# A change to a kernel

A Trainium2 kernel in Tile for eight cores. Each change is traced through the code before it is run; then its result is given, and at the end why.

## The inputs

From the reference program:

~~~python
kernel_name = 'mk_prb_d1_jaxref_r4_b4c94a'
~~~

The reference program's inputs, by name, type and shape, before any split over the cores:

~~~text
L0_attn_x: bfloat16 [4, 2048, 256]
L0_attn_Wq: bfloat16 [256, 256]
L0_attn_bq: bfloat16 [256]
L0_attn_Wk: bfloat16 [256, 256]
L0_attn_bk: bfloat16 [256]
L0_attn_Wv: bfloat16 [256, 256]
L0_attn_bv: bfloat16 [256]
L0_attn_Wp: bfloat16 [256, 256]
L0_attn_bp: bfloat16 [256]
L0_attn_bias_table: bfloat16 [499, 16]
L0_attn_temperature: bfloat16 [1]
L0_ffn_w1: bfloat16 [1024, 256]
L0_ffn_b1: bfloat16 [1024]
L0_ffn_w2: bfloat16 [256, 1024]
L0_ffn_b2: bfloat16 [256]
~~~

## The kernel

This version passes the check below.

~~~python
import numpy as np
import ml_dtypes
import concourse.bass as bass
import concourse.tile as tile
from concourse import mybir
from contextlib import ExitStack
FP = mybir.dt.float32
BF = mybir.dt.bfloat16
ALU = mybir.AluOpType
ACTF = mybir.ActivationFunctionType
AX = mybir.AxisListType
ET = mybir.EngineType
NTOK = 2048
EMB = 256
NH = 16
NHG = 4
NT = 16
WLEN = 768
SLOTS = 3
QB = [(0, 512), (512, 256), (768, 128), (896, 128)]
KORD = [0, 1, 2, 3, 4, 5, 8, 9, 10, 11, 12, 13, 6, 7, 14, 15]
BIAS = {(6, 0): 1, (7, 0): 0, (7, 1): 1, (14, 0): 3, (15, 0): 2, (15, 1): 3}
def input_shard_spec():
    return {"L0_attn_x": (("core_a", "core_b"), None, None)}
def kernel(tc, ins, outs):
    nc = tc.nc
    out = outs[0]
    pid = nc.partition_id()
    half = pid % 2
    ident_np = np.eye(128, dtype=np.float32).astype(ml_dtypes.bfloat16)
    ident_d = nc.inline_tensor(ident_np, name="ident_c")
    flip_d = nc.inline_tensor(np.ascontiguousarray(ident_np[::-1]), name="flip_c")
    scr = nc.dram_tensor("bias_scr", [NH, WLEN], BF)
    scr2 = nc.dram_tensor("bias_scr2", [NH, 512], BF)
    with ExitStack() as st:
        con = st.enter_context(tc.sbuf_pool(name="con", bufs=1))
        wk = st.enter_context(tc.sbuf_pool(name="wk", bufs=2))
        pp = st.enter_context(tc.sbuf_pool(name="pp", bufs=5))
        w1p = st.enter_context(tc.sbuf_pool(name="w1p", bufs=1))
        dr = st.enter_context(tc.tile_pool(name="dr", bufs=1, space=bass.MemoryType.DRAM))
        ps_s = st.enter_context(tc.psum_pool(name="ps_s", bufs=2))
        ps_a = st.enter_context(tc.psum_pool(name="ps_a", bufs=1))
        ps_m = st.enter_context(tc.psum_pool(name="ps_m", bufs=1))
        st.enter_context(tc.manual_schedule(engines={ET.Activation, ET.PE, ET.DVE, ET.Pool}))
        nc.scalar.preload_act_table_set("natural_log_exp_and_others")
        xo = con.tile([128, NT, EMB], BF, name="xo")
        xv = ins["L0_attn_x"][0].rearrange("(i two p) c -> two p i c", two=2, p=128)
        own = xv[bass.ds(half, 1)].rearrange("o p i c -> (o p) i c")
        oth = xv[bass.ds(1 - half, 1)].rearrange("o p i c -> (o p) i c")
        nc.sync.dma_start(out=xo[:, 0:2], in_=own[:, 0:2])
        nc.sync.dma_start(out=xo[:, 2:4], in_=own[:, 2:4])
        wraw = {}
        def load_w(nm, eng):
            t = con.tile([128, 2, EMB], BF, name="raw" + nm)
            eng.dma_start(out=t[:], in_=ins["L0_attn_" + nm].rearrange("(k p) c -> p k c", p=128))
            wraw[nm] = t
        load_w("Wk", nc.scalar)
        load_w("Wq", nc.scalar)
        ident = con.tile([128, 128], BF, name="ident")
        nc.scalar.dma_start(out=ident[:], in_=ident_d[:, :])
        brow = con.tile([1, 3, NH, 32], BF, name="brow")
        nc.gpsimd.memset(brow[:], 0.0)
        nc.gpsimd.memset(brow[:, 1, :, 16:17], 1.0)
        tmp1 = con.tile([128, 1], BF, name="tmp1")
        with nc.allow_non_contiguous_dma(reason="padded bias rows"):
            nc.scalar.dma_start(out=tmp1[:], in_=ins["L0_attn_temperature"][:].partition_broadcast(128))
            for k, nm in enumerate(("bq", "bk", "bv")):
                nc.sync.dma_start(out=brow[:, k, :, 0:16], in_=ins["L0_attn_" + nm].rearrange("(o h d) -> o h d", o=1, d=16))
            nc.sync.dma_start(out=xo[:, 4:8], in_=own[:, 4:8])
            load_w("Wv", nc.sync)
        nc.sync.dma_start(out=xo[:, 8:12], in_=oth[:, 0:4])
        tab = con.tile([128, 4, NH], BF, name="tab")
        tv = ins["L0_attn_bias_table"]
        nc.sync.dma_start(out=xo[:, 12:16], in_=oth[:, 4:8])
        flip = con.tile([128, 128], BF, name="flip")
        wpad = {}
        for nm in ("Wk", "Wq"):
            t = con.tile([128, 2, NH, 32], BF, name="pad" + nm)
            nc.gpsimd.memset(t[:], 0.0)
            wpad[nm] = t
        epsb = con.tile([128, 1], FP, name="epsb")
        nc.vector.memset(epsb[:], 1e-5)
        one1 = con.tile([1, 1], BF, name="one1")
        nc.vector.memset(one1[:], 1.0)
        ones = con.tile([128, 128], BF, name="ones")
        nc.vector.memset(ones[:], 1.0 / 1024.0)
        wz = con.tile([128, 512], BF, name="wz")
        nc.vector.memset(wz[:], 0.0)
        vt = con.tile([128, NT, NH, 32], BF, name="vt")
        nc.gpsimd.memset(vt[:, 0:4, :, 16:32], 1.0)
        wp_pad = con.tile([128, NHG, EMB], BF, name="wp_pad")
        w1n = con.tile([128, 8, EMB], BF, name="w1n")
        w2n = con.tile([128, 2, 1024], BF, name="w2n")
        bpb = con.tile([128, EMB], BF, name="bpb")
        b2b = con.tile([128, EMB], BF, name="b2b")
        b1b = con.tile([128, 8], BF, name="b1b")
        sc = con.tile([128, 1], FP, name="sc")
        bqk = con.tile([128, 3, NHG], FP, name="bqk")
        bqs = con.tile([128, NHG], FP, name="bqs")
        bv_b = con.tile([128, NHG], BF, name="bv_b")
        def later_loads():
            nc.sync.dma_start(out=tab[:, 0:3, :], in_=tv[0:384, :].rearrange("(k p) h -> p k h", p=128))
            nc.sync.dma_start(out=tab[0:115, 3, :], in_=tv[384:499, :])
            nc.sync.dma_start(out=flip[:], in_=flip_d[:, :])
            nc.sync.dma_start(out=w1n[:], in_=ins["L0_ffn_w1"].rearrange("(t p) c -> p t c", p=128))
            nc.sync.dma_start(out=w2n[:], in_=ins["L0_ffn_w2"].rearrange("(t p) c -> p t c", p=128))
            wpv = ins["L0_attn_Wp"].rearrange("(g j d) c -> j d g c", j=4, d=16)
            for j in range(4):
                nc.sync.dma_start(out=wp_pad[32 * j:32 * j + 16, :, :], in_=wpv[j])
            nc.sync.dma_start(out=bpb[:], in_=ins["L0_attn_bp"][:].partition_broadcast(128))
            nc.sync.dma_start(out=b2b[:], in_=ins["L0_ffn_b2"][:].partition_broadcast(128))
            with nc.allow_non_contiguous_dma(reason="tiny"):
                nc.sync.dma_start(out=b1b[:], in_=ins["L0_ffn_b1"].rearrange("(t p) -> p t", p=128))
        mv = con.tile([128, NT, 2], FP, name="mv")
        rstd = con.tile([128, NT], FP, name="rstd")
        xnT = con.tile([128, 2, NTOK], BF, name="xnT")
        kT = con.tile([128, NHG, NTOK], BF, name="kT")
        qT = con.tile([128, NHG, 1024], BF, name="qT")
        xns = {}
        def stats(i0, n):
            bs = [wk.tile([128, 6], FP, name="bs%d" % k) for k in range(n)]
            for k in range(n):
                nc.vector.bn_stats(bs[k][:], xo[:, i0 + k, :])
                if k:
                    nc.vector.bn_aggr(mv[:, i0 + k - 1, :], bs[k - 1][:])
            nc.vector.bn_aggr(mv[:, i0 + n - 1, :], bs[n - 1][:])
        def ln_rstd(i0, n):
            s = slice(i0, i0 + n)
            nc.scalar.activation(rstd[:, s], mv[:, s, 1], ACTF.Ln, bias=epsb[:])
            nc.scalar.activation(rstd[:, s], rstd[:, s], ACTF.Exp, scale=-0.5)
        def ln_apply(c, zs, eng):
            if c not in xns:
                xns[c] = wk.tile([128, 4, EMB], BF, name="xn")
            for z in zs:
                i = 4 * c + z
                eng.tensor_scalar(xns[c][:, z, :], xo[:, i, :], mv[:, i, 0:1], rstd[:, i:i + 1], op0=ALU.subtract, op1=ALU.mult)
        def transp(c, pool, nm, split=False):
            pt = pool.tile([128, 2, 512], BF, name=nm)
            for z in range(4):
                for k in range(2):
                    nc.tensor.transpose(pt[:, k, 128 * z:128 * z + 128], xns[c][:, z, 128 * k:128 * k + 128], ident[:])
                if split:
                    warm_up(1, 256)
            cs = slice(512 * c, 512 * c + 512)
            if split:
                nc.vector.tensor_copy(xnT[:, 0, cs], pt[:, 0, :])
                nc.scalar.copy(xnT[:, 1, cs], pt[:, 1, :])
            else:
                nc.vector.tensor_copy(xnT[:, :, cs], pt[:])
        def proj_mm(p, nm, g, cs):
            for k in range(2):
                nc.tensor.matmul(p, wpad[nm][:, k, 4 * g:4 * g + 4, :].rearrange("p h d -> p (h d)"), xnT[:, k, cs], start=(k == 0), stop=(k == 1))
        def proj_k(g, a, w):
            p = ps_m.tile([128, w], FP, name="M")
            proj_mm(p[:], "Wk", g, slice(a, a + w))
            nc.vector.tensor_scalar_add(kT[:, g, a:a + w], p[:], bqk[:, 1, g:g + 1])
        def proj_q(g, a, w):
            p = ps_m.tile([128, w], FP, name="M")
            proj_mm(p[:], "Wq", g, slice(a, a + w))
            nc.vector.tensor_scalar(qT[:, g, a:a + w], p[:], bqk[:, 0, g:g + 1], sc[:], op0=ALU.add, op1=ALU.mult)
        def proj_v(i):
            p = ps_m.tile([128, 2, EMB], FP, name="M")
            for z in range(2):
                for k in range(2):
                    nc.tensor.matmul(p[:, z, :], xnT[:, k, 128 * (i + z):128 * (i + z) + 128], wraw["Wv"][:, k, :], start=(k == 0), stop=(k == 1))
            nc.vector.tensor_copy(vt[:, i:i + 2, :, 0:16], p[:].rearrange("p z (h d) -> p z h d", d=16))
        biasT = con.tile([128, 4, NH, 128], BF, name="biasT")
        wext = con.tile([NH, WLEN], FP, name="wext")
        whl = con.tile([NH, WLEN], BF, name="whl")
        t498 = con.tile([NH, 1], FP, name="t498")
        def bias_prep():
            pb = ps_m.tile([NH, 512], BF, name="M")
            for k in range(4):
                nc.tensor.transpose(pb[:, 128 * k:128 * k + 128], tab[:, k, :], ident[:])
            nc.vector.tensor_copy(t498[:], pb[:, 498:499])
            nc.vector.tensor_scalar(whl[:, 0:499], pb[:, 0:499], t498[:], sc[0:NH, :], op0=ALU.subtract, op1=ALU.mult)
            nc.sync.dma_start(out=scr[:, :], in_=whl[:])
            nc.sync.dma_start(out=scr2[:, :], in_=whl[:, bass.ds(half * 256, 512)])
            sa, sb = scr[:, :], scr2[:, :]
            for blk in range(4):
                if blk < 2:
                    src = bass.AP(sa.tensor, 128 * (1 + 2 * blk), [[1, 128], [WLEN, NH], [1, 128]])
                else:
                    src = bass.AP(sb.tensor, 256 * (blk - 2), [[1, 128], [512, NH], [1, 128]])
                nc.sync.dma_start(out=biasT[:, blk], in_=src)
        alpha1 = con.tile([128, 8], FP, name="alpha1")
        b1 = con.tile([128, 8], FP, name="b1")
        w1T = con.tile([128, 2, 1024], BF, name="w1T")
        w2T = con.tile([128, 8, EMB], BF, name="w2T")
        al2 = con.tile([128, EMB], FP, name="al2")
        hT = con.tile([128, 8, 1024], BF, name="hT")
        base = con.tile([128, 8, EMB], FP, name="base")
        cb = con.tile([128, EMB], FP, name="cb")
        sg = w1p.tile([128, 8, EMB], BF, name="sg")
        sl = w1p.tile([128, 8, EMB], BF, name="sl")
        w2r = w1p.tile([128, 8, EMB], BF, name="w2r")
        bvr = con.tile([128, NHG, 128], BF, name="bvr")
        def f_alpha(z):
            nc.vector.tensor_reduce(alpha1[:, z:z + 1], w1n[:, z, :], axis=AX.X, op=ALU.add, apply_absolute_value=True)
            if z == 7:
                nc.vector.tensor_scalar_mul(alpha1[:], alpha1[:], 1.0 / EMB)
                nc.vector.tensor_copy(b1[:], b1b[:])
        def f_sign(dst, src, z):
            s = slice(2 * z, 2 * z + 2)
            nc.vector.tensor_scalar(sg[:, s, :], src[:, s, :], 0.0, None, op0=ALU.is_gt)
            nc.vector.tensor_scalar(sl[:, s, :], src[:, s, :], 0.0, None, op0=ALU.is_lt)
            nc.vector.tensor_sub(dst[:, s, :], sg[:, s, :], sl[:, s, :])
        def f_w1t(q):
            pt = ps_m.tile([128, 2, 256], BF, name="M")
            for k in range(2):
                for t in range(2):
                    nc.tensor.transpose(pt[:, k, 128 * t:128 * t + 128], sg[:, 2 * q + t, 128 * k:128 * k + 128], ident[:])
            nc.vector.tensor_copy(w1T[:, :, 256 * q:256 * q + 256], pt[:])
        def f_w2t(q):
            pt = ps_m.tile([128, 2, EMB], BF, name="M")
            for t in range(2):
                for d in range(2):
                    nc.tensor.transpose(pt[:, t, 128 * d:128 * d + 128], w2n[:, d, 128 * (2 * q + t):128 * (2 * q + t) + 128], ident[:])
            nc.vector.tensor_copy(w2r[:, 2 * q:2 * q + 2, :], pt[:])
        def f_abs(z):
            s = slice(2 * z, 2 * z + 2)
            nc.vector.tensor_mul(sg[:, s, :], w2T[:, s, :], w2r[:, s, :])
        part = {}
        down_done = set()
        def piece(key, n, z, shape, mm, done):
            if z == 0:
                part[key] = ps_m.tile(shape, FP, name="M")
            mm(part[key], z)
            if z == n - 1:
                done(part.pop(key))
        def f_al2(z):
            def mm(p, z):
                for t in (2 * z, 2 * z + 1):
                    nc.tensor.matmul(p[:], ones[:], sg[:, t, :], start=(t == 0), stop=(t == 7))
            piece("al2", 4, z, [128, EMB], mm, lambda p: nc.vector.tensor_copy(al2[:], p[:]))
        def f_cb():
            nc.vector.tensor_copy(bvr[:], bv_b[:].unsqueeze(2).to_broadcast([128, NHG, 128]))
            pc = ps_m.tile([128, EMB], FP, name="M")
            for g in range(NHG):
                nc.tensor.matmul(pc[:], bvr[:, g, :], wp_pad[:, g, :], start=(g == 0), stop=(g == NHG - 1))
            nc.vector.tensor_add(cb[:], pc[:], bpb[:])
            nc.vector.tensor_add(cb[:], cb[:], b2b[:])
            for i in range(8):
                nc.gpsimd.tensor_tensor(base[:, i, :], xo[:, i, :], cb[:], op=ALU.add)
        def f_up(t):
            p = ps_s.tile([128, 2, 512], FP, name="S")
            for c in range(2):
                for k in range(2):
                    nc.tensor.matmul(p[:, c, :], w1T[:, k, 128 * t:128 * t + 128], xnT[:, k, 512 * c:512 * c + 512], start=(k == 0), stop=(k == 1))
            nc.scalar.activation(hT[:, t, :].rearrange("p (c f) -> p c f", c=2), p[:], ACTF.Gelu, bias=b1[:, t:t + 1], scale=alpha1[:, t:t + 1])
        def f_down(i, z):
            def mm(p, z):
                for t in (2 * z, 2 * z + 1):
                    nc.tensor.matmul(p[:], hT[:, t, 128 * i:128 * i + 128], w2T[:, t, :], start=(t == 0), stop=(t == 7))
            def done(p):
                down_done.add(i)
                yb = wk.tile([128, EMB], FP, name="yb")
                nc.vector.tensor_mul(yb[:], p[:], al2[:])
                nc.gpsimd.tensor_tensor(base[:, i, :], base[:, i, :], yb[:], op=ALU.add)
            piece("down", 4, z, [128, EMB], mm, done)
        attT = con.tile([128, NHG, 1024], BF, name="attT")
        ob = con.tile([128, 8, EMB], BF, name="ob")
        mask = [16 + (i % 16) for i in range(32)]
        units = []
        for bi, (q0, qw) in enumerate(QB):
            m = 512 // qw
            for g in range(NHG):
                for kg in range(NT // m):
                    for j in range(4):
                        units.append((bi, g, kg, j))
        nb0 = NHG * NT * 4
        tiles = [units[i:min(i + SLOTS, nb0)] for i in range(0, nb0, SLOTS)]
        gelu_at = len(tiles)
        tiles += [units[i:i + SLOTS] for i in range(nb0, len(units), SLOTS)]
        state = {}
        fill = []
        ofill = []
        vfill = []
        def norm_piece(bi, g, accs, den, a, w):
            q0, qw = QB[bi]
            nc.vector.reciprocal(den[:, a:a + w], den[:, a:a + w])
            nc.vector.tensor_mul(attT[:, g, q0 + a:q0 + a + w], accs[:, a:a + w], den[:, a:a + w])
            if g == NHG - 1 and a + w == qw:
                for i in range(q0 // 128, (q0 + qw) // 128):
                    for z in range(2):
                        ofill.append(lambda i=i, z=z: out_tile(i, z))
                ofill.append(lambda: send_block(bi))
        def out_tile(i, z):
            assert i in down_done
            def mm(p, z):
                for g in (2 * z, 2 * z + 1):
                    nc.tensor.matmul(p[:], attT[:, g, 128 * i:128 * i + 128], wp_pad[:, g, :], start=(g == 0), stop=(g == NHG - 1))
            piece("out", 2, z, [128, EMB], mm, lambda p: nc.vector.tensor_add(ob[:, i, :], p[:], base[:, i, :]))
        def send_block(bi):
            q0, qw = QB[bi]
            i0, n = q0 // 128, qw // 128
            mine = ob[:, i0:i0 + n, :].rearrange("p i c -> p (i c)")
            every = dr.tile([128, 8, n * EMB], BF, name="every%d" % bi)
            with tc.collective(replica_groups=[list(range(8))], shared_outs=[every[:]], sems=1) as cc:
                (recv,) = cc.sems
                inc = cc.remote_dma_broadcast_einops(every[:], mine, remote_sem=recv, repeat="R p f -> S p R f")
                cc.wait_inc(recv, inc, acquire=[every[:]])
            ov = out.rearrange("b (i two p) c -> p b two i c", two=2, p=128)
            ev = every[:].rearrange("p (b two) (i c) -> p b two i c", two=2, c=EMB)
            for t in range(2):
                eng = nc.scalar if (bi == len(QB) - 1 and t) else nc.sync
                if n == 1:
                    eng.dma_start(out=ov[:, :, t, i0], in_=ev[:, :, t, 0])
                else:
                    for b in range(4):
                        eng.dma_start(out=ov[:, b, t, i0:i0 + n, :], in_=ev[:, b, t])
        def finish_head_group(bi, g):
            q0, qw = QB[bi]
            acc = state.pop((bi, g))
            accs = wk.tile([128, 512], FP, name="accs")
            den = wk.tile([128, 512], FP, name="den")
            nc.vector.tensor_copy(accs[:, 0:qw], acc[:, 0:qw])
            nc.vector.stream_shuffle(den[:, 0:qw], accs[:, 0:qw], mask)
            if bi == len(QB) - 1 and g == NHG - 1:
                for q in (vfill, ofill):
                    while q:
                        q.pop(0)()
                nc.scalar.activation(den[:, 0:qw], den[:, 0:qw], ACTF.Ln)
                nc.scalar.activation(den[:, 0:qw], den[:, 0:qw], ACTF.Exp, scale=-1.0)
                nc.vector.tensor_mul(attT[:, g, q0:q0 + qw], accs[:, 0:qw], den[:, 0:qw])
                for z in range(2):
                    out_tile(q0 // 128, z)
                send_block(bi)
                return
            for a in range(0, qw, 64):
                vfill.append(lambda a=a: norm_piece(bi, g, accs, den, a, 64))
        def emit_S(tu):
            S = ps_s.tile([128, SLOTS, 512], FP, name="S")
            for z in range(4):
                for s, (bi, g, kg, j) in enumerate(tu):
                    q0, qw = QB[bi]
                    m = 512 // qw
                    if z >= m:
                        continue
                    r = slice(32 * j, 32 * j + 32)
                    kt = KORD[kg * m + z]
                    nc.tensor.matmul(S[:, s, z * qw:(z + 1) * qw], kT[r, g, 128 * kt:128 * kt + 128], qT[r, g, q0:q0 + qw], start=True, stop=True, tile_position=(32 * j, 0))
            for s, (bi, g, kg, j) in enumerate(tu):
                q0, qw = QB[bi]
                m = 512 // qw
                for z in range(m):
                    kt = KORD[kg * m + z]
                    for il in range(2):
                        if (kt, il) in BIAS and q0 <= 128 * il < q0 + qw:
                            a = z * qw + 128 * il - q0
                            nc.tensor.matmul(S[:, s, a:a + 128], flip[:], biasT[:, BIAS[(kt, il)], 4 * g + j, :], start=False, stop=True, skip_group_check=True)
            return S
        def emit_exp(tu, S):
            P = pp.tile([128, SLOTS, 512], BF, name="P")
            n = len(tu)
            nc.scalar.activation(P[:, 0:n, :], S[:, 0:n, :], ACTF.Exp)
            return P
        def emit_AV(key, tu, P):
            bi, g = key
            q0, qw = QB[bi]
            m = 512 // qw
            if key not in state:
                state[key] = ps_a.tile([128, 512], FP, name="acc")
            acc = state[key]
            for z in range(m):
                for s, (ub, ug, kg, j) in enumerate(tu):
                    if (ub, ug) != key:
                        continue
                    n = kg * m + z
                    nc.tensor.matmul(acc[32 * j:32 * j + 32, 0:qw], vt[:, KORD[n], 4 * g + j, :], P[:, s, z * qw:(z + 1) * qw], start=(n == 0), stop=(n == NT - 1), tile_position=(0, 32 * j))
            if any(u[:2] == key and u[2] == NT // m - 1 and u[3] == 3 for u in tu):
                finish_head_group(bi, g)
                return True
            return False
        warm = ps_a.tile([128, 512], FP, name="acc")
        def warm_up(n, w=512):
            for _ in range(n):
                nc.tensor.matmul(warm[:, 0:w], ones[:], wz[:, 0:w], start=True, stop=True)
        warm_up(18)
        for nm in ("Wk", "Wq"):
            nc.scalar.copy(wpad[nm][:, :, :, 0:16], wraw[nm][:].rearrange("p k (h d) -> p k h d", d=16))
        stats(0, 4)
        ln_rstd(0, 4)
        nc.vector.tensor_scalar(sc[:], tmp1[:], 0.1, 10.0, op0=ALU.max, op1=ALU.min)
        nc.vector.reciprocal(sc[:], sc[:])
        nc.vector.tensor_scalar_mul(sc[:], sc[:], 1.0 / 16.0)
        pbias = ps_m.tile([128, 3, NHG], FP, name="M")
        for k in range(3):
            for g in range(NHG):
                nc.tensor.matmul(pbias[:, k, g:g + 1], brow[:, k, 4 * g:4 * g + 4, :].rearrange("o h d -> o (h d)"), one1[:], start=True, stop=True)
        ln_apply(0, range(4), nc.vector)
        nc.vector.tensor_copy(bqk[:], pbias[:])
        nc.vector.tensor_scalar_mul(bqs[:], bqk[:, 0, :], sc[:])
        transp(0, ps_s, "S", split=True)
        nc.vector.tensor_copy(bv_b[:], pbias[:, 2, :])
        pk = ps_s.tile([128, SLOTS, 512], FP, name="S")
        warm_up(2)
        proj_mm(pk[:, 1, :], "Wq", 0, slice(0, 512))
        proj_mm(pk[:, 0, :], "Wk", 0, slice(0, 512))
        stats(4, 4)
        ln_rstd(4, 4)
        nc.scalar.activation(qT[:, 0, 0:256], pk[:, 1, 0:256], ACTF.Identity, bias=bqs[:, 0:1], scale=sc[:])
        nc.vector.tensor_scalar(qT[:, 0, 256:512], pk[:, 1, 256:512], bqk[:, 0, 0:1], sc[:], op0=ALU.add, op1=ALU.mult)
        nc.scalar.activation(kT[:, 0, 0:128], pk[:, 0, 0:128], ACTF.Identity, bias=bqk[:, 1, 0:1])
        nc.vector.tensor_scalar_add(kT[:, 0, 128:512], pk[:, 0, 128:512], bqk[:, 1, 0:1])
        nc.gpsimd.memset(tab[:], 0.0)
        nc.gpsimd.memset(wp_pad[:], 0.0)
        later_loads()
        def dve_pool_apply(c, nd):
            ln_apply(c, range(nd), nc.vector)
            ln_apply(c, range(nd, 4), nc.gpsimd)
        def late_memsets():
            nc.gpsimd.memset(vt[:, 4:16, :, 16:32], 1.0)
            nc.gpsimd.memset(whl[:], 0.0)
        slot = {
            0: [lambda: None, lambda: dve_pool_apply(1, 1), lambda: proj_v(0), lambda: stats(8, 1)],
            1: [late_memsets, lambda: proj_v(2), lambda: stats(9, 3)],
            2: [lambda: ln_rstd(8, 4), lambda: dve_pool_apply(2, 1)],
            3: [lambda: transp(1, ps_m, "M"), lambda: stats(12, 1)],
            4: [lambda: proj_k(0, 512, 512), lambda: stats(13, 1)],
            5: [lambda: proj_v(4), lambda: stats(14, 2)],
            6: [lambda: transp(2, ps_m, "M"), bias_prep],
            7: [lambda: proj_k(0, 1024, 512), lambda: ln_rstd(12, 4), lambda: dve_pool_apply(3, 1)],
            8: [lambda: proj_v(8)], 9: [lambda: proj_v(10)],
            10: [lambda: transp(3, ps_m, "M")], 11: [lambda: proj_k(0, 1536, 512)],
            12: [lambda: proj_v(12)], 13: [lambda: proj_v(6)], 14: [lambda: proj_v(14)],
        }
        def kq(g):
            return [lambda c=c: proj_k(g, 256 * c, 256) for c in range(8)] + [lambda c=c: proj_q(g, 256 * c, 256) for c in range(2)]
        kq1 = kq(1)
        fill += kq1[8:] + kq1[:8]
        fill += [lambda q=q: f_w1t(q) for q in range(4)] + kq(2)
        fill += [lambda q=q: f_w2t(q) for q in range(4)] + kq(3)
        late = [lambda z=z: f_al2(z) for z in range(4)] + [f_cb]
        fill += [lambda g=g, c=c: proj_q(g, 256 * c, 256) for g in range(4) for c in (2, 3)]
        vfill += [lambda z=z: f_sign(sg, w1n, z) for z in range(4)]
        vlate = [lambda z=z: f_alpha(z) for z in range(8)]
        vlate2 = [lambda z=z: f_sign(w2T, w2r, z) for z in range(4)] + [lambda z=z: f_abs(z) for z in range(4)] + [lambda: fill.extend(late)]
        fill2 = [lambda i=i, z=z: f_down(i, z) for i in range(8) for z in range(4)]
        pend = []
        for t, tu in enumerate(tiles):
            if t == gelu_at:
                while pend:
                    emit_AV(*pend.pop(0)[1:])
                while fill or vfill:
                    for q in (vfill, fill):
                        if q:
                            q.pop(0)()
                for u in range(8):
                    f_up(u)
                fill += fill2
            S = emit_S(tu)
            for fn in slot.get(t, []):
                if fn is slot[t][0] and t in (0, 2):
                    fn()
            P = emit_exp(tu, S)
            if t == 30:
                vfill += vlate
            if t == 52:
                vfill += vlate2
            closing = any(p[0] <= t - 2 and p[1] != pend[0][1] for p in pend) if pend else False
            if t >= 12 and vfill and not closing:
                vfill.pop(0)()
            done = False
            while pend and pend[0][0] <= t - 2 and not (done and pend[0][1] not in state):
                done = emit_AV(*pend.pop(0)[1:]) or done
            for fn in slot.get(t, []):
                if not (fn is slot[t][0] and t in (0, 2)):
                    fn()
            if t >= 15:
                first = [fill, ofill] if (len(fill) > 16 or "down" in part) else [ofill, fill]
                for q in first:
                    if q:
                        q.pop(0)()
                        break
            for key in sorted(set(u[:2] for u in tu)):
                pend.append((t, key, tu, P))
        while pend:
            emit_AV(*pend.pop(0)[1:])
            while vfill:
                vfill.pop(0)()
            while ofill:
                ofill.pop(0)()
~~~

## The check

Each version is built for the chip and then run in the instruction-level simulator with its race detector on. The run must end, and the outputs must be finite and agree with the reference within bounds. A version can fail by a data race, a semaphore race, a deadlock, NaN or inf, wrong values, a read of memory that it has not written, or a refusal by the build. The simulator fills memory that was never written with NaN and refuses most reads of bytes that still belong to an earlier tile. Tile gives a tile its slot at its first write; tiles of one tag take their slots in the order in which the code first writes them, while other ready work may be reordered; a deadlock over slots is found when the kernel is built.

## Change 1, to the kernel above

~~~diff
--- before.py
+++ after.py
@@ -88,6 +88,7 @@
         nc.vector.memset(wz[:], 0.0)
         vt = con.tile([128, NT, NH, 32], BF, name="vt")
         nc.gpsimd.memset(vt[:, 0:4, :, 16:32], 1.0)
+        nc.gpsimd.memset(vt[:, 4:16, :, 16:32], 1.0)
         wp_pad = con.tile([128, NHG, EMB], BF, name="wp_pad")
         w1n = con.tile([128, 8, EMB], BF, name="w1n")
         w2n = con.tile([128, 2, 1024], BF, name="w2n")
@@ -98,6 +99,10 @@
         bqk = con.tile([128, 3, NHG], FP, name="bqk")
         bqs = con.tile([128, NHG], FP, name="bqs")
         bv_b = con.tile([128, NHG], BF, name="bv_b")
+        whl = con.tile([NH, WLEN], BF, name="whl")
+        nc.gpsimd.memset(wp_pad[:], 0.0)
+        nc.gpsimd.memset(tab[:], 0.0)
+        nc.gpsimd.memset(whl[:], 0.0)
         def later_loads():
             nc.sync.dma_start(out=tab[:, 0:3, :], in_=tv[0:384, :].rearrange("(k p) h -> p k h", p=128))
             nc.sync.dma_start(out=tab[0:115, 3, :], in_=tv[384:499, :])
@@ -134,19 +139,12 @@
             for z in zs:
                 i = 4 * c + z
                 eng.tensor_scalar(xns[c][:, z, :], xo[:, i, :], mv[:, i, 0:1], rstd[:, i:i + 1], op0=ALU.subtract, op1=ALU.mult)
-        def transp(c, pool, nm, split=False):
-            pt = pool.tile([128, 2, 512], BF, name=nm)
+        def transp(c):
+            pt = ps_m.tile([128, 2, 512], BF, name="M")
             for z in range(4):
                 for k in range(2):
                     nc.tensor.transpose(pt[:, k, 128 * z:128 * z + 128], xns[c][:, z, 128 * k:128 * k + 128], ident[:])
-                if split:
-                    warm_up(1, 256)
-            cs = slice(512 * c, 512 * c + 512)
-            if split:
-                nc.vector.tensor_copy(xnT[:, 0, cs], pt[:, 0, :])
-                nc.scalar.copy(xnT[:, 1, cs], pt[:, 1, :])
-            else:
-                nc.vector.tensor_copy(xnT[:, :, cs], pt[:])
+            nc.vector.tensor_copy(xnT[:, :, 512 * c:512 * c + 512], pt[:])
         def proj_mm(p, nm, g, cs):
             for k in range(2):
                 nc.tensor.matmul(p, wpad[nm][:, k, 4 * g:4 * g + 4, :].rearrange("p h d -> p (h d)"), xnT[:, k, cs], start=(k == 0), stop=(k == 1))
@@ -165,8 +163,6 @@
                     nc.tensor.matmul(p[:, z, :], xnT[:, k, 128 * (i + z):128 * (i + z) + 128], wraw["Wv"][:, k, :], start=(k == 0), stop=(k == 1))
             nc.vector.tensor_copy(vt[:, i:i + 2, :, 0:16], p[:].rearrange("p z (h d) -> p z h d", d=16))
         biasT = con.tile([128, 4, NH, 128], BF, name="biasT")
-        wext = con.tile([NH, WLEN], FP, name="wext")
-        whl = con.tile([NH, WLEN], BF, name="whl")
         t498 = con.tile([NH, 1], FP, name="t498")
         def bias_prep():
             pb = ps_m.tile([NH, 512], BF, name="M")
@@ -304,11 +300,8 @@
             ev = every[:].rearrange("p (b two) (i c) -> p b two i c", two=2, c=EMB)
             for t in range(2):
                 eng = nc.scalar if (bi == len(QB) - 1 and t) else nc.sync
-                if n == 1:
-                    eng.dma_start(out=ov[:, :, t, i0], in_=ev[:, :, t, 0])
-                else:
-                    for b in range(4):
-                        eng.dma_start(out=ov[:, b, t, i0:i0 + n, :], in_=ev[:, b, t])
+                for b in range(4):
+                    eng.dma_start(out=ov[:, b, t, i0:i0 + n, :], in_=ev[:, b, t])
         def finish_head_group(bi, g):
             q0, qw = QB[bi]
             acc = state.pop((bi, g))
@@ -372,11 +365,11 @@
                 finish_head_group(bi, g)
                 return True
             return False
-        warm = ps_a.tile([128, 512], FP, name="acc")
         def warm_up(n, w=512):
             for _ in range(n):
                 nc.tensor.matmul(warm[:, 0:w], ones[:], wz[:, 0:w], start=True, stop=True)
-        warm_up(18)
+        warm = ps_a.tile([128, 512], FP, name="acc")
+        warm_up(15)
         for nm in ("Wk", "Wq"):
             nc.scalar.copy(wpad[nm][:, :, :, 0:16], wraw[nm][:].rearrange("p k (h d) -> p k h d", d=16))
         stats(0, 4)
@@ -390,39 +383,43 @@
                 nc.tensor.matmul(pbias[:, k, g:g + 1], brow[:, k, 4 * g:4 * g + 4, :].rearrange("o h d -> o (h d)"), one1[:], start=True, stop=True)
         ln_apply(0, range(4), nc.vector)
         nc.vector.tensor_copy(bqk[:], pbias[:])
+        nc.vector.tensor_copy(bv_b[:], pbias[:, 2, :])
         nc.vector.tensor_scalar_mul(bqs[:], bqk[:, 0, :], sc[:])
-        transp(0, ps_s, "S", split=True)
-        nc.vector.tensor_copy(bv_b[:], pbias[:, 2, :])
-        pk = ps_s.tile([128, SLOTS, 512], FP, name="S")
+        pts = [ps_s.tile([128, 512], BF, name="S") for _ in range(2)]
+        for z in range(4):
+            for k in range(2):
+                nc.tensor.transpose(pts[k][:, 128 * z:128 * z + 128], xns[0][:, z, 128 * k:128 * k + 128], ident[:])
         warm_up(2)
-        proj_mm(pk[:, 1, :], "Wq", 0, slice(0, 512))
-        proj_mm(pk[:, 0, :], "Wk", 0, slice(0, 512))
-        stats(4, 4)
-        ln_rstd(4, 4)
-        nc.scalar.activation(qT[:, 0, 0:256], pk[:, 1, 0:256], ACTF.Identity, bias=bqs[:, 0:1], scale=sc[:])
-        nc.vector.tensor_scalar(qT[:, 0, 256:512], pk[:, 1, 256:512], bqk[:, 0, 0:1], sc[:], op0=ALU.add, op1=ALU.mult)
-        nc.scalar.activation(kT[:, 0, 0:128], pk[:, 0, 0:128], ACTF.Identity, bias=bqk[:, 1, 0:1])
-        nc.vector.tensor_scalar_add(kT[:, 0, 128:512], pk[:, 0, 128:512], bqk[:, 1, 0:1])
-        nc.gpsimd.memset(tab[:], 0.0)
-        nc.gpsimd.memset(wp_pad[:], 0.0)
+        nc.scalar.copy(xnT[:, 1, 0:512], pts[1][:])
+        nc.vector.tensor_copy(xnT[:, 0, 0:512], pts[0][:])
+        pq = [ps_s.tile([128, 256], FP, name="S") for _ in range(2)]
+        pk = ps_m.tile([128, 512], FP, name="M")
+        for k in range(2):
+            for z in range(2):
+                nc.tensor.matmul(pq[z][:], wpad["Wq"][:, k, 0:4, :].rearrange("p h d -> p (h d)"), xnT[:, k, 256 * z:256 * z + 256], start=(k == 0), stop=(k == 1))
+        proj_mm(pk[:], "Wk", 0, slice(0, 512))
+        warm_up(3)
+        stats(4, 2)
+        nc.scalar.activation(qT[:, 0, 0:256], pq[0][:], ACTF.Identity, bias=bqs[:, 0:1], scale=sc[:])
+        nc.vector.tensor_scalar(qT[:, 0, 256:512], pq[1][:], bqk[:, 0, 0:1], sc[:], op0=ALU.add, op1=ALU.mult)
+        nc.vector.tensor_scalar_add(kT[:, 0, 0:128], pk[:, 0:128], bqk[:, 1, 0:1])
+        nc.vector.tensor_scalar_add(kT[:, 0, 128:512], pk[:, 128:512], bqk[:, 1, 0:1])
+        stats(6, 2)
         later_loads()
         def dve_pool_apply(c, nd):
             ln_apply(c, range(nd), nc.vector)
             ln_apply(c, range(nd, 4), nc.gpsimd)
-        def late_memsets():
-            nc.gpsimd.memset(vt[:, 4:16, :, 16:32], 1.0)
-            nc.gpsimd.memset(whl[:], 0.0)
         slot = {
-            0: [lambda: None, lambda: dve_pool_apply(1, 1), lambda: proj_v(0), lambda: stats(8, 1)],
-            1: [late_memsets, lambda: proj_v(2), lambda: stats(9, 3)],
-            2: [lambda: ln_rstd(8, 4), lambda: dve_pool_apply(2, 1)],
-            3: [lambda: transp(1, ps_m, "M"), lambda: stats(12, 1)],
-            4: [lambda: proj_k(0, 512, 512), lambda: stats(13, 1)],
-            5: [lambda: proj_v(4), lambda: stats(14, 2)],
-            6: [lambda: transp(2, ps_m, "M"), bias_prep],
+            0: [lambda: proj_v(0), lambda: ln_rstd(4, 4), lambda: dve_pool_apply(1, 1), lambda: stats(8, 1)],
+            1: [lambda: proj_v(2), lambda: stats(9, 2)],
+            2: [lambda: stats(11, 1), lambda: warm_up(1)],
+            3: [lambda: transp(1), lambda: ln_rstd(8, 4), lambda: dve_pool_apply(2, 2)],
+            4: [lambda: proj_k(0, 512, 512), lambda: stats(12, 1)],
+            5: [lambda: proj_v(4), lambda: stats(13, 1)],
+            6: [lambda: stats(14, 2), bias_prep, lambda: transp(2)],
             7: [lambda: proj_k(0, 1024, 512), lambda: ln_rstd(12, 4), lambda: dve_pool_apply(3, 1)],
             8: [lambda: proj_v(8)], 9: [lambda: proj_v(10)],
-            10: [lambda: transp(3, ps_m, "M")], 11: [lambda: proj_k(0, 1536, 512)],
+            10: [lambda: transp(3)], 11: [lambda: proj_k(0, 1536, 512)],
             12: [lambda: proj_v(12)], 13: [lambda: proj_v(6)], 14: [lambda: proj_v(14)],
         }
         def kq(g):
@@ -448,11 +445,9 @@
                             q.pop(0)()
                 for u in range(8):
                     f_up(u)
+                nc.scalar.preload_act_table_set("natural_log_exp_and_others")
                 fill += fill2
             S = emit_S(tu)
-            for fn in slot.get(t, []):
-                if fn is slot[t][0] and t in (0, 2):
-                    fn()
             P = emit_exp(tu, S)
             if t == 30:
                 vfill += vlate
@@ -465,8 +460,7 @@
             while pend and pend[0][0] <= t - 2 and not (done and pend[0][1] not in state):
                 done = emit_AV(*pend.pop(0)[1:]) or done
             for fn in slot.get(t, []):
-                if not (fn is slot[t][0] and t in (0, 2)):
-                    fn()
+                fn()
             if t >= 15:
                 first = [fill, ofill] if (len(fill) > 16 or "down" in part) else [ofill, fill]
                 for q in first:
~~~

### Trace

1. Diff, in order.
   - Pool memsets move up: `vt[:, 4:16, :, 16:32]`, `wp_pad`, `tab`, `whl`. `whl` is declared earlier and `wext` goes.
   - `transp(c)` now always uses tag "M" of `ps_m`, with one vector copy. `split` and its warm matmuls go.
   - `send_block` uses the four-way loop for n = 1 as well.
   - `warm` (tag "acc", `ps_a`, bufs=1) is created after `def warm_up`; 15 warm matmuls instead of 18.
   - Prologue: `bv_b` copy earlier; `pts` (two "S" tiles), `pq` (two "S" tiles), `pk` in "M"; `warm_up(2)`, `warm_up(3)`; stats split 4-5 and 6-7.
   - `slot` table rearranged. Slot 2 is now `stats(11, 1)` and `warm_up(1)`.
   - A table-set preload follows the `f_up` calls.
   - Both early/late filters on slot functions go, so every function runs after the `emit_AV` loop.

2. Moved memsets: does each precede the bytes' later writers? `tab` and `wp_pad` exist before `def later_loads`, and the loads are called at the end of the prologue, so zeroing is earlier in the code and Tile orders the overlapping DMA writes after it. `whl` [16, 768] is zeroed and `bias_prep` writes columns 0-498, so 499-767 read by the `scr` store are zeros. `vt` columns 16-31 of tiles 4-15 are filled before `proj_v` writes columns 0-15. These are all SBUF, which GpSimd may write. Closed.

3. PSUM space: "S" is sized by [128, 3, 512] fp32, 6 KiB, 3 banks, times 2 = 6. "acc" takes 1 and "M" takes 1. Total 8 of 8 banks; `pts` and `pq` are smaller than the tag's maximum.

4. Do the "S" rotations in the prologue stall? First writes run `pts[0]`, `pts[1]`, `pq[0]`, `pq[1]`, then the S tiles of the loop. `pts[0]` is last read by `nc.vector.tensor_copy(xnT[:, 0, 0:512], pts[0][:])` and `pts[1]` by the scalar copy. Both are coded before `pq`. `pq[0]` and `pq[1]` are read by ScalarE and VectorE before the first `emit_S`. The two k-accumulations interleave, but in separate slots, hence separate banks, so neither start flag clears the other's bits (the Trainium skill, PSUM page, puts the cleared region at one 2 KiB bank). Closed.

5. Does `pk` in "M" meet a live `pbias`? `pbias` has two readers, `tensor_copy(bqk[:], pbias[:])` and `tensor_copy(bv_b[:], pbias[:, 2, :])`, and both come before the first `pk` write. `pk` is [128, 512] fp32, one bank exactly. It is read by two VectorE adds before `proj_v(0)` takes "M" in trip 0. No stall.

6. Statistics against their users. Trip 0: `ln_rstd(4, 4)` after stats 4-7, then apply 1, then stats 8. Trip 1: stats 9-10; trip 2: 11; trip 3: `transp(1)`, `ln_rstd(8, 4)`, apply 2. Trips 4-6: stats 12, 13, 14-15; trip 7: `ln_rstd(12, 4)` and apply 3; `transp(3)` at trip 10. No read precedes its write.

7. Keys and values in time? Unit index is 4*kg, three units per tile. kg=4 starts at unit 16, tile 5; `proj_k(0, 512, 512)` is in trip 4. kg=6 (kt 8) starts at tile 8; `transp(2)` in trip 6 and its projection in trip 7. kg=10 (kt 12) starts at tile 13; its projection is in trip 11. `proj_v(4)` at trip 5 serves AV of tile 5 at trip 7. `bias_prep` at trip 6 serves kt 6, kg=12, unit 48, tile 16. Each precedes its use.

8. `send_block` with n = 1: `ov[:, b, t, i0:i0 + 1, :]` is [128, 1, 256] and `ev[:, b, t]` is [128, 1, 256]. Shapes agree. The table preload after Gelu selects the set used by Exp and Ln later, and is queued after the eight Gelu activations.

9. The "acc" tag has one slot. Its tiles in first-write order are `warm`, then the accumulator of head group (0, 0), and so on. When is the second one first written? `if key not in state: state[key] = ps_a.tile(...)` runs in `emit_AV`, whose loop is `while pend and pend[0][0] <= t - 2`.
   - t = 0: `pend` empty at the loop; (0, (0,0), ...) appended at the end.
   - t = 1: 0 <= -1 is false.
   - t = 2: 0 <= 0 is true; `emit_AV` allocates acc and its matmul with start=(n == 0) writes it.

10. What still uses `warm` after that? In the same trip 2, after the loop, `for fn in slot.get(t, []): fn()` calls `stats(11, 1)` and then `warm_up(1)`, which issues `nc.tensor.matmul(warm[:, 0:w], ...)`. The former first-function early path, which ran ahead of `emit_AV` for t in (0, 2), has been deleted, and `warm_up(1)` would have been second in the list in any case.

11. Question: can acc get its slot before that last `warm` matmul? A tile's release depends on all its accessors, and `warm` counts 15 + 2 + 3 + 1 matmuls, the last of them the trip-2 one. acc needs the only slot, so its first AV matmul waits for that release. Both are TensorE instructions, and `tc.manual_schedule(engines={ET.Activation, ET.PE, ET.DVE, ET.Pool})` names PE, which keeps code order there. The AV matmul stands before the `warm_up(1)` matmul on PE: AV waits for the slot, the slot for `warm_up(1)`, and `warm_up(1)` for AV in the queue. That is a cycle with no other exit.

12. Does the earlier code contain the same shape? All its `warm` matmuls (18, the four inside the split transpose, and 2) come before the loop, so the release precedes trip 2. The cycle is new. Reordering of ready work could only undo it if PE were not under the manual schedule, and it is listed there.

13. Weighing: steps 2 to 8 leave no fault in data, shape or bank. The slot cycle of steps 9 to 11 is met in trip 2 on every schedule that respects PE code order, and such a cycle is found when the kernel is built. The forecast is a deadlock over the single "acc" slot.

Verdict before the run: it deadlocks (chance of passing: 8 in 100).

### Result

The version deadlocked.

~~~text
concourse.bass_interp.DeadlockException: Deadlock detected!
Tile acc_357 (needed by I-358, InstMatmult from kernel.py::363) is waiting for a slot of tag 'acc' (without tag= or offset=, a tile's tag is its name) of pool 'ps_a' (bufs=1); all of that tag's slots are held by acc_201.
If the tiles on a line above must be live at the same time, raise bufs= for their tag or give some of them another tag.
Core 0, ins I-359, InstMatmult from kernel.py::363 deadlocked waiting for instruction I-358, InstMatmult from kernel.py::363 to start in instruction I-359
Core 0, ins I-360, InstMatmult from kernel.py::363 deadlocked waiting for instruction I-359, InstMatmult from kernel.py::363 to start in instruction I-360
Core 0, ins I-364, InstMatmult from kernel.py::370 deadlocked waiting for instruction I-360, InstMatmult from kernel.py::363 to start in instruction I-364
Core 0, ins I-366, InstMatmult from kernel.py::335 deadlocked waiting for instruction I-364, InstMatmult from kernel.py::370 to start in instruction I-366
Core 0, ins I-367, InstMatmult from kernel.py::335 deadlocked waiting for instruction I-366, InstMatmult from kernel.py::335 to start in instruction I-367
Core 0, ins I-368, InstMatmult from kernel.py::335 deadlocked waiting for instruction I-367, InstMatmult from kernel.py::335 to start in instruction I-368
Core 0, ins I-370, InstActivation from kernel.py::349 deadlocked waiting for instruction I-366, InstMatmult from kernel.py::335 to complete in instruction I-370
Core 0, ins I-370, InstActivation from kernel.py::349 deadlocked waiting for instruction I-368, InstMatmult from kernels/t
~~~

## Trying a fix

Steps 9 to 11 found it. `acc_201` is `warm`; `acc_357`, needed by I-358 (line 363, `emit_AV`), waits for its slot, while I-364 (line 370) is the late `warm_up(1)`. A repair must issue that matmul before trip 2; slot 1 does so and keeps it.

~~~diff
--- before.py
+++ after.py
@@ -412,6 +412,6 @@
         slot = {
             0: [lambda: proj_v(0), lambda: ln_rstd(4, 4), lambda: dve_pool_apply(1, 1), lambda: stats(8, 1)],
-            1: [lambda: proj_v(2), lambda: stats(9, 2)],
-            2: [lambda: stats(11, 1), lambda: warm_up(1)],
+            1: [lambda: proj_v(2), lambda: stats(9, 2), lambda: warm_up(1)],
+            2: [lambda: stats(11, 1)],
             3: [lambda: transp(1), lambda: ln_rstd(8, 4), lambda: dve_pool_apply(2, 2)],
             4: [lambda: proj_k(0, 512, 512), lambda: stats(12, 1)],
~~~

No `emit_AV` runs in trips 0 and 1, so all 21 `warm` matmuls now stand ahead of the first accumulator write on PE, and the one slot is free when trip 2 asks for it. PSUM stays at 8 banks. The "M" and "S" tiles, statistics, keys and values keep code order, with each write before its use. The remaining risk is a hidden fault in the added table preload or the four-way output stores, which looks small. Chance of passing: 90 in 100.

The patched version passed the check.

The pass confirms that moving `warm_up(1)` to slot 1 cures the cycle for the check, on a version not run on a chip. All 21 warm matmuls stay; only the last one's place in trip 2 is given up. "A repair must issue that matmul before trip 2" is too strong: ahead of the `emit_AV` loop in trip 2 would also do. The other `warm` calls precede the loop and need no mending.

## Why change 1 failed

The deciding rule is Tile's: a tile is released only after all its accessors, and a tag with `bufs=1` gives its next tile no slot before that. `manual_schedule` lists `ET.PE`, so the late matmul could not overtake the accumulator's. In the passing kernel every `warm` matmul stands before the loop, so the slot was free by the first `emit_AV`.

On a chip. The build stops while the instructions are being ordered, so no program exists and nothing reaches a chip.

The trace in hindsight. Steps 9 to 11 decided it and hold, as does step 12's count for the passing kernel. That the holder of the slot is `warm` follows by elimination, since no other tile of the tag is written earlier. The doubts of steps 2 to 8 (moved memsets, banks, "S" and "M" rotation, statistics, projections, the n = 1 store and the table preload) are settled for this check, since the patched version keeps all of those lines and passed.

To carry over. When a use of a long-lived tile moves into a loop, check every tile of the same tag. At `bufs=1`, no access to the older tile may be held behind the first write of the next one, whether by the kept code order of an engine or by a dependency. With more slots the same cycle arises once every slot is held by such a tile.
